# Scalar engine schedule in the attention loop: placement of the next chunk's decay Exp and of the key-norm Sqrt relative to the streamed items

A Trainium2 kernel in raw Bass, reviewed for correctness before it was run.

## The reference

~~~python
import numpy as np
import jax
import jax.numpy as jnp
def _softmax(x, axis=-1):
    return jax.nn.softmax(x, axis=axis)
def _gelu(x):
    return jax.nn.gelu(x, approximate=True)
def _silu(x):
    return jax.nn.silu(x)
def _sigmoid(x):
    return jax.nn.sigmoid(x)
def _layernorm(x, axis=-1, eps=1e-05):
    m = jnp.mean(x, axis=axis, keepdims=True)
    v = jnp.var(x, axis=axis, keepdims=True)
    return (x - m) / jnp.sqrt(v + eps)
def _scatter_add(tgt, idx, src, axis=0):
    return tgt.at[idx].add(src)
def _segment_sum(src, seg, n):
    return jax.ops.segment_sum(src, seg, n)
kernel_name = 'mk_lm_tower_d1_tok_ids1024_r4_af2e3e'
def setup_inputs(seed: int=0):
    np.random.seed(seed)
    _w = jnp.asarray
    def _rec_inputs():
        import jax
        import jax.numpy as jnp
        _rk = jax.random.key(seed)
        x = jax.random.randint(jax.random.fold_in(_rk, 1), (16, 256), 0, 12564, jnp.int32)
        return x
    x = _rec_inputs()
    def _L0_tok_setup():
        import jax, jax.numpy as jnp
        import numpy as np
        NUM_EMBEDDINGS = 50257
        EMBEDDING_DIM = 256
        key = jax.random.key(seed)
        k_x, k_w = jax.random.split(key)
        x = jax.random.randint(k_x, (8, 512), 0, NUM_EMBEDDINGS, dtype=jnp.int32)
        w = jax.random.normal(k_w, (NUM_EMBEDDINGS, EMBEDDING_DIM), dtype=jnp.float32)
        return {'x': x, 'w': w}
    _L0_tok_all = _L0_tok_setup()
    _L0_tok_in = {k: v for k, v in _L0_tok_all.items() if k in ('w',)}
    del _L0_tok_all
    def _L0_attn_setup():
        import jax, jax.numpy as jnp
        import numpy as np
        B, T, D = (2, 512, 256)
        HEAD_DIM, N_HEADS, N_HH, HEAD_V_DIM, CONV_SIZE = (128, 8, 3, 128, 4)
        def _short_conv(x, w):
            cs = w.shape[-1]
            t = x.shape[1]
            xp = jnp.pad(x, ((0, 0), (cs - 1, 0), (0, 0)))
            y = sum((xp[:, i:i + t, :] * w[:, i] for i in range(cs)))
            return jax.nn.silu(y)
        def _l2norm(x, eps=1e-06):
            return x * jax.lax.rsqrt(jnp.sum(x * x, -1, keepdims=True) + eps)
        def _forward(x, Wq, Wk, Wv, Wb, Wa, A_log, dt_bias, conv_q, conv_k, conv_v, Wg, rms_weight, Wo):
            b, t, _ = x.shape
            h, d, dv, nh = (N_HEADS, HEAD_DIM, HEAD_V_DIM, N_HH)
            q = _short_conv(x @ Wq, conv_q).reshape(b, t, h, d)
            k = _short_conv(x @ Wk, conv_k).reshape(b, t, nh, h, d).transpose(0, 1, 3, 2, 4)
            v = _short_conv(x @ Wv, conv_v).reshape(b, t, nh, h, dv).transpose(0, 1, 3, 2, 4)
            beta = 2.0 * jax.nn.sigmoid(x @ Wb).reshape(b, t, nh, h).transpose(0, 1, 3, 2)
            g = -jnp.exp(A_log) * jax.nn.softplus(x @ Wa + dt_bias)
            q = _l2norm(q) * d ** (-0.5)
            k = _l2norm(k)
            def step(S, inp):
                qt, kt, vt, bt, gt = inp
                S = S * jnp.exp(gt)[..., None, None]
                for i in range(nh):
                    ki, vi, bi = (kt[:, :, i], vt[:, :, i], bt[:, :, i])
                    kS = jnp.einsum('bhd,bhde->bhe', ki, S)
                    S = S + bi[..., None, None] * (ki[..., None] * (vi - kS)[:, :, None, :])
                o = jnp.einsum('bhd,bhde->bhe', qt, S)
                return (S, o)
            xs = tuple((jnp.moveaxis(a, 1, 0) for a in (q, k, v, beta, g)))
            S0 = jnp.zeros((b, h, d, dv), x.dtype)
            _, o = jax.lax.scan(step, S0, xs)
            o = jnp.moveaxis(o, 0, 1)
            gate = (x @ Wg).reshape(b, t, h, dv)
            o = o * jax.lax.rsqrt(jnp.mean(o * o, -1, keepdims=True) + 1e-05) * rms_weight
            o = o * jax.nn.silu(gate)
            return o.reshape(b, t, h * dv) @ Wo
        key = jax.random.key(seed)
        ks = jax.random.split(key, 16)
        h, d, dv, nh, cs = (N_HEADS, HEAD_DIM, HEAD_V_DIM, N_HH, CONV_SIZE)
        f = lambda k, shape, s=0.02: jax.random.normal(k, shape, jnp.float32) * s
        return {'x': f(ks[0], (B, T, D), 1.0), 'cos': f(ks[1], (T, d), 1.0), 'sin': f(ks[2], (T, d), 1.0), 'Wq': f(ks[3], (D, h * d)), 'Wk': f(ks[4], (D, h * d * nh)), 'Wv': f(ks[5], (D, h * dv * nh)), 'Wb': f(ks[6], (D, h * nh)), 'Wa': f(ks[7], (D, h)), 'A_log': jnp.log(jax.random.uniform(ks[8], (h,), jnp.float32, 0.5, 8.0)), 'dt_bias': f(ks[9], (h,), 0.1), 'conv_q': f(ks[10], (h * d, cs), 0.5), 'conv_k': f(ks[11], (h * d * nh, cs), 0.5), 'conv_v': f(ks[12], (h * dv * nh, cs), 0.5), 'Wg': f(ks[13], (D, h * dv)), 'rms_weight': jnp.ones((dv,), jnp.float32), 'Wo': f(ks[14], (h * dv, D))}
    _L0_attn_all = _L0_attn_setup()
    _L0_attn_in = {k: v for k, v in _L0_attn_all.items() if k in ('cos', 'sin', 'Wq', 'Wk', 'Wv', 'Wb', 'Wa', 'A_log', 'dt_bias', 'conv_q', 'conv_k', 'conv_v', 'Wg', 'rms_weight', 'Wo')}
    del _L0_attn_all
    def _L0_ffn_setup():
        import math
        import jax, jax.numpy as jnp
        import numpy as np
        NUM_EXPERTS = 8
        CAPACITY_FACTOR = 1.5
        key = jax.random.key(seed)
        ks = jax.random.split(key, 4)
        B, T, D, F, E = (4, 512, 256, 1024, NUM_EXPERTS)
        scale = 0.02
        return {'x': jax.random.normal(ks[0], (B, T, D), dtype=jnp.float32), 'router_w': jax.random.normal(ks[1], (E, D), dtype=jnp.float32) * scale, 'w1': jax.random.normal(ks[2], (E, D, F), dtype=jnp.float32) * scale, 'b1': jnp.zeros((E, F), dtype=jnp.float32), 'w2': jax.random.normal(ks[3], (E, F, D), dtype=jnp.float32) * scale, 'b2': jnp.zeros((E, D), dtype=jnp.float32)}
    _L0_ffn_all = _L0_ffn_setup()
    _L0_ffn_in = {k: v for k, v in _L0_ffn_all.items() if k in ('router_w', 'w1', 'b1', 'w2', 'b2')}
    del _L0_ffn_all
    return {'x': x, 'L0_tok_w': _L0_tok_in['w'], 'L0_attn_cos': _L0_attn_in['cos'], 'L0_attn_sin': _L0_attn_in['sin'], 'L0_attn_Wq': _L0_attn_in['Wq'], 'L0_attn_Wk': _L0_attn_in['Wk'], 'L0_attn_Wv': _L0_attn_in['Wv'], 'L0_attn_Wb': _L0_attn_in['Wb'], 'L0_attn_Wa': _L0_attn_in['Wa'], 'L0_attn_A_log': _L0_attn_in['A_log'], 'L0_attn_dt_bias': _L0_attn_in['dt_bias'], 'L0_attn_conv_q': _L0_attn_in['conv_q'], 'L0_attn_conv_k': _L0_attn_in['conv_k'], 'L0_attn_conv_v': _L0_attn_in['conv_v'], 'L0_attn_Wg': _L0_attn_in['Wg'], 'L0_attn_rms_weight': _L0_attn_in['rms_weight'], 'L0_attn_Wo': _L0_attn_in['Wo'], 'L0_ffn_router_w': _L0_ffn_in['router_w'], 'L0_ffn_w1': _L0_ffn_in['w1'], 'L0_ffn_b1': _L0_ffn_in['b1'], 'L0_ffn_w2': _L0_ffn_in['w2'], 'L0_ffn_b2': _L0_ffn_in['b2']}
def reference(x, L0_tok_w, L0_attn_cos, L0_attn_sin, L0_attn_Wq, L0_attn_Wk, L0_attn_Wv, L0_attn_Wb, L0_attn_Wa, L0_attn_A_log, L0_attn_dt_bias, L0_attn_conv_q, L0_attn_conv_k, L0_attn_conv_v, L0_attn_Wg, L0_attn_rms_weight, L0_attn_Wo, L0_ffn_router_w, L0_ffn_w1, L0_ffn_b1, L0_ffn_w2, L0_ffn_b2):
    import jax
    import jax.numpy as jnp
    def _L0_tok_ref(x, w):
        import jax, jax.numpy as jnp
        import numpy as np
        NUM_EMBEDDINGS = 50257
        EMBEDDING_DIM = 256
        return jnp.take(w, x, axis=0)
    def _L0_attn_ref(x, cos, sin, Wq, Wk, Wv, Wb, Wa, A_log, dt_bias, conv_q, conv_k, conv_v, Wg, rms_weight, Wo):
        import jax, jax.numpy as jnp
        import numpy as np
        B, T, D = (2, 512, 256)
        HEAD_DIM, N_HEADS, N_HH, HEAD_V_DIM, CONV_SIZE = (128, 8, 3, 128, 4)
        def _short_conv(x, w):
            cs = w.shape[-1]
            t = x.shape[1]
            xp = jnp.pad(x, ((0, 0), (cs - 1, 0), (0, 0)))
            y = sum((xp[:, i:i + t, :] * w[:, i] for i in range(cs)))
            return jax.nn.silu(y)
        def _l2norm(x, eps=1e-06):
            return x * jax.lax.rsqrt(jnp.sum(x * x, -1, keepdims=True) + eps)
        def _forward(x, Wq, Wk, Wv, Wb, Wa, A_log, dt_bias, conv_q, conv_k, conv_v, Wg, rms_weight, Wo):
            b, t, _ = x.shape
            h, d, dv, nh = (N_HEADS, HEAD_DIM, HEAD_V_DIM, N_HH)
            q = _short_conv(x @ Wq, conv_q).reshape(b, t, h, d)
            k = _short_conv(x @ Wk, conv_k).reshape(b, t, nh, h, d).transpose(0, 1, 3, 2, 4)
            v = _short_conv(x @ Wv, conv_v).reshape(b, t, nh, h, dv).transpose(0, 1, 3, 2, 4)
            beta = 2.0 * jax.nn.sigmoid(x @ Wb).reshape(b, t, nh, h).transpose(0, 1, 3, 2)
            g = -jnp.exp(A_log) * jax.nn.softplus(x @ Wa + dt_bias)
            q = _l2norm(q) * d ** (-0.5)
            k = _l2norm(k)
            def step(S, inp):
                qt, kt, vt, bt, gt = inp
                S = S * jnp.exp(gt)[..., None, None]
                for i in range(nh):
                    ki, vi, bi = (kt[:, :, i], vt[:, :, i], bt[:, :, i])
                    kS = jnp.einsum('bhd,bhde->bhe', ki, S)
                    S = S + bi[..., None, None] * (ki[..., None] * (vi - kS)[:, :, None, :])
                o = jnp.einsum('bhd,bhde->bhe', qt, S)
                return (S, o)
            xs = tuple((jnp.moveaxis(a, 1, 0) for a in (q, k, v, beta, g)))
            S0 = jnp.zeros((b, h, d, dv), x.dtype)
            _, o = jax.lax.scan(step, S0, xs)
            o = jnp.moveaxis(o, 0, 1)
            gate = (x @ Wg).reshape(b, t, h, dv)
            o = o * jax.lax.rsqrt(jnp.mean(o * o, -1, keepdims=True) + 1e-05) * rms_weight
            o = o * jax.nn.silu(gate)
            return o.reshape(b, t, h * dv) @ Wo
        return _forward(x, Wq, Wk, Wv, Wb, Wa, A_log, dt_bias, conv_q, conv_k, conv_v, Wg, rms_weight, Wo)
    def _L0_ffn_ref(x, router_w, w1, b1, w2, b2):
        import math
        import jax, jax.numpy as jnp
        import numpy as np
        NUM_EXPERTS = 8
        CAPACITY_FACTOR = 1.5
        B, T, D = x.shape
        E = router_w.shape[0]
        N = B * T
        C = max(math.ceil(CAPACITY_FACTOR * N / E), 1)
        x_flat = x.reshape(N, D)
        logits = x_flat @ router_w.T
        probs = jax.nn.softmax(logits, axis=-1)
        chosen_e = jnp.argmax(probs, axis=-1)
        chosen_p = jnp.max(probs, axis=-1)
        onehot = jax.nn.one_hot(chosen_e, E, dtype=jnp.float32)
        pos = jnp.take_along_axis(jnp.cumsum(onehot, axis=0), chosen_e[:, None], axis=1)[:, 0] - 1.0
        pos = pos.astype(jnp.int32)
        kept = pos < C
        pos_c = jnp.clip(pos, 0, C - 1)
        buf = jnp.zeros((E, C, D), dtype=x.dtype).at[chosen_e, pos_c].add(x_flat * kept[:, None].astype(x.dtype))
        h = jax.nn.gelu(jnp.einsum('ecd,edf->ecf', buf, w1) + b1[:, None, :], approximate=False)
        eo = jnp.einsum('ecf,efd->ecd', h, w2) + b2[:, None, :]
        y = eo[chosen_e, pos_c] * (chosen_p * kept.astype(x.dtype))[:, None]
        return y.reshape(B, T, D)
    h = _L0_tok_ref(x, L0_tok_w)
    h = h + _L0_attn_ref(_layernorm(h, axis=-1), L0_attn_cos, L0_attn_sin, L0_attn_Wq, L0_attn_Wk, L0_attn_Wv, L0_attn_Wb, L0_attn_Wa, L0_attn_A_log, L0_attn_dt_bias, L0_attn_conv_q, L0_attn_conv_k, L0_attn_conv_v, L0_attn_Wg, L0_attn_rms_weight, L0_attn_Wo)
    h = h + _L0_ffn_ref(_layernorm(h, axis=-1), L0_ffn_router_w, L0_ffn_w1, L0_ffn_b1, L0_ffn_w2, L0_ffn_b2)
    return h
_drawn_inputs = setup_inputs
def setup_inputs(seed=0):
    import zlib
    import numpy as np
    out = dict(_drawn_inputs(seed))
    spreads = {'L0_attn_rms_weight': (1.0, 0.6), 'L0_ffn_b1': (0.0, 0.8), 'L0_ffn_b2': (0.0, 0.405)}
    factors = {'L0_attn_Wb': 6.601, 'L0_attn_Wa': 8.0, 'L0_attn_A_log': 2.82, 'L0_attn_dt_bias': 32.009}
    for name, (base, spread) in spreads.items():
        noise = np.random.default_rng([zlib.crc32(name.encode()), seed]).standard_normal(out[name].shape)
        drawn = base * np.exp(spread * noise) if base else spread * noise
        out[name] = jnp.asarray(drawn.astype(out[name].dtype))
    for name, factor in factors.items():
        out[name] = (out[name] * factor).astype(out[name].dtype)
    return out
~~~

## The kernel before

This version passed the check below.

Parts that the change does not touch are left out, as marked.

~~~python
from contextlib import ExitStack
import concourse.bass as bass
from concourse import mybir
ALU = mybir.AluOpType
ACT = mybir.ActivationFunctionType
F32 = mybir.dt.float32
BF16 = mybir.dt.bfloat16
I32 = mybir.dt.int32
AX_X = mybir.AxisListType.X
P = 128
B, T, D = 16, 256, 256
N = B * T
H, HD, NH, CS = 8, 128, 3, 4
KD_ = D // P
E, F = 8, 1024
CAP = -(-3 * N // (2 * E))
C = 32
NC_ = T // C
R = NH * C
CB = B * C
IT = H * NC_
LEVELS = 5
TT = 2 * NH + 1
QT = NH
GATE = TT
G_MIN = -104.0
LN_EPS, L2_EPS, RMS_EPS = 1e-5, 1e-6, 1e-5
NT = N // P
TRASH = E * CAP
STREAM = [("c", 0), ("c", 1), ("c", 2), ("c", 3), ("d", 0), ("c", 4), ("c", 5), ("c", 6),
          ("kn", 0), ("kn", 1), ("kn", 2), ("kn", 3), ("vn", 0), ("vn", 1), ("vn", 2), ("vn", 3), ("g", 0)]
FIRST = [s for s in STREAM if s[0] in "dcg"]
N0, NS = len(FIRST), len(STREAM)
N_AFTER = [(1, 1), (1, 1), (1, 1), (1, 0), (0, 0)]
def build(nc, x, w_tok, wq, wk, wv, wb, wa, a_log, dt_bias, conv_q, conv_k, conv_v, wg,
          rms_weight, wo, router_w, w1, b1, w2, b2, out):
    with ExitStack() as ctx:
        def sem(name):
            return ctx.enter_context(nc.semaphore(name))
        h_dram = nc.dram_tensor("h_dram", [N, D], F32, kind="Internal").ap()
        o_dram = nc.dram_tensor("o_dram", [H, P, B, T], F32, kind="Internal").ap()
        xe_dram = nc.dram_tensor("xe_dram", [TRASH + N, D], F32, kind="Internal").ap()
        ye_dram = nc.dram_tensor("ye_dram", [TRASH, D], F32, kind="Internal").ap()
        ident = ctx.enter_context(nc.sbuf_tensor("ident", [P, P], F32))
        with ExitStack() as attn:
            def sb(name, shape, dt=F32):
                return attn.enter_context(nc.sbuf_tensor(name, shape, dt))
# ... lines 48 to 67 left out
        k = {"h2": ctx.enter_context(nc.sbuf_tensor("h2", [P, NT, D], F32)),
             "weight": ctx.enter_context(nc.sbuf_tensor("weight", [P, NT], F32)),
             "slot": ctx.enter_context(nc.sbuf_tensor("slot_of", [P, NT], I32))}
        ex = {"w1": w1, "b1": b1, "w2": w2, "b2": b2, "loaded": [sem(f"d_w{u}") for u in range(2)]}
        for name, shape in (("w1s", [P, 2, KD_, F]), ("w2s", [P, 2, F // P, D]), ("b1s", [P, 2, F // P]),
                            ("b2s", [P, 2, D])):
            ex[name] = ctx.enter_context(nc.sbuf_tensor(name, shape, F32))
# ... lines 75 to 93 left out
def embed(nc, t, head, ident, x, w_tok, wb, wa, a_log, dt_bias, h_dram, xe_dram, sem):
    QN = 4
    QT_ = NT // QN
    with ExitStack() as ctx:
        def sb(name, shape, dt=F32):
            return ctx.enter_context(nc.sbuf_tensor(name, shape, dt))
# ... lines 100 to 119 left out
        pt = ctx.enter_context(nc.psum_tensor("pt", [P, 4, 512], F32))
        pg = ctx.enter_context(nc.psum_tensor("pg", [P, 2, 512], F32))
# ... lines 122 to 286 left out
        def _(act):
# ... lines 288 to 292 left out
            for q in range(QN):
# ... lines 294 to 299 left out
                act.wait_ge(s_var, q + 1)
                act.activation(stat[:, 2, qs], stat[:, 1, qs], ACT.Sqrt, bias=eps_ln[:, :],
                               scale=1.0 / D).then_inc(s_sd, 1)
            for m in range((QN - 1) * QT_ // 2, QN * QT_ // 2):
# ... lines 304 to 348 left out
def attention(nc, t, head, ident, o_dram, sem):
    with ExitStack() as ctx:
        def sb(name, shape, dt=F32):
            return ctx.enter_context(nc.sbuf_tensor(name, shape, dt))
# ... lines 353 to 377 left out
        og = sb("og", [P, CB])
        sm = sb("sm", [R, 6, B])
        sdec = sb("sdec", [P, B])
        tok = sb("tok", [C, 2, B])
        tok2 = sb("tok2", [C, B // 2, C])
        ps = lambda name, shape: ctx.enter_context(nc.psum_tensor(name, shape, F32))
# ... lines 384 to 388 left out
        GW = [wa_, wb_]
        GT = [tb, ta]
        KKB = [wa_, wb_, tb[:, 0, :], tb[:, 1, :]]
        KSB = [tb[:, 0, :], tb[:, 1, :], ta[:, 0, :], ta[:, 1, :]]
        XB = [wa_, wb_, tb[:, 0, :], tb[:, 1, :]]
        SUB = [ta[:, 1, :], wa_, wb_, tb[:, 0, :]]
        o_ps, rms_ps, s_ps = ta[:, 0, :], tb[:, 1, :], ta[:, 1, 0:B]
        S = {n: sem("m_" + n) for n in (
            "item", "item_out", "kkp", "z0t", "qs", "tok", "p2", "zn", "ytt", "ks", "x",
            "o", "su", "rms", "small", "up", "y0", "p2m", "zadd", "r", "state", "halo", "conv", "rr",
            "t1", "sn", "z0", "y", "xo", "silu", "osq", "oqs", "rt", "gtri", "dt", "diag", "qsq",
            "gate", "dsum", "sdn", "u0", "yi", "u0b", "yib", "og", "stored", "passed")}
        S["w"] = head["loaded"]
        W_DMAS = 2 * 8 + 3
        NSM = 9
        NCV = (CS - 1) * TT
        NTOK = 4
# ... lines 406 to 417 left out
                with sp.Fori(0, NC_ - 1) as c:
                    store(h, c, h * NC_ + c)
                load_head(sp, head, h + 1)
                store(h, NC_ - 1, h * NC_ + NC_ - 1)
            with sp.Fori(0, NC_ - 1) as c:
                store(H - 1, c, (H - 1) * NC_ + c)
            load_head(sp, head, 0)
            store(H - 1, NC_ - 1, IT - 1)
            sp.wait_ge(S["stored"], 16 * (IT + 2))
            sp.wait_ge(S["w"], 16 * W_DMAS * (H + 1))
        @block.tensor
        def _(pe):
            def item(kind, a, base, k, it, chunk):
                bank = pj[:, k % 2, :]
                if not (it is None and k < 2):
                    pe.wait_ge(S["item_out"], base + k - 1)
                if kind == "d":
                    pe.wait_ge(S["gtri"], 1 if it is None else it + 2)
                    mm = pe.matmul(bank, t["suf3"][:, :], gtri[:, :, :], start=True, stop=True)
                elif kind in "cg":
                    tile = a if kind == "c" else GATE
                    for h2 in range(KD_):
                        mm = pe.matmul(bank, w_h[:, h2, tile, :], chunk(h2),
                                       start=(h2 == 0), stop=(h2 == KD_ - 1))
                else:
                    src = kq if kind == "kn" else vq
                    for j in range(4):
                        mm = pe.transpose(bank[0:R, j * HD:(j + 1) * HD],
                                          src[:, 4 * a + j, 0:NH, :], ident[:, :])
                mm.then_inc(S["item"], 1)
            def sum_chunk(nxt):
                pe.wait_ge(S["gtri"], nxt + 1)
                pe.matmul(s_ps, t["ones"][0:C, :], gtri[:, :, C - 1], start=True, stop=True
                          ).then_inc(S["dsum"], 1)
            sum_chunk(0)
            pe.wait_ge(S["w"], 16 * W_DMAS)
            for k, (kind, a) in enumerate(FIRST):
                item(kind, a, 0, k, None, lambda h2: t["xnT"][:, h2, 0, :])
            with pe.Fori(0, IT) as it:
                base = it * NS + N0
                nxt = (it + 1) % NC_
                def chunk(h2):
                    return t["xnT"][:, h2, bass.ds(nxt, 1), :].rearrange("p a c -> p (a c)")
                todo = [(k, *s) for k, s in enumerate(STREAM)]
                def stream(n):
                    for _ in range(n):
                        k, kind, a = todo.pop(0)
                        if kind == "c" and a == 0:
                            pe.wait_ge(S["w"], wneed)
                        item(kind, a, base, k, it, chunk)
                wneed = ((it + 1) // NC_ + 1) * (16 * W_DMAS)
                pe.wait_ge(S["state"], it * 4 + 1)
                pe.wait_ge(S["sdn"], it + 1)
                sum_chunk(it + 1)
                pe.wait_ge(S["silu"], (it + 1) * TT)
                for g in range(4):
                    if g == 3:
                        pe.wait_ge(S["rt"], it + 1)
                    else:
                        pe.wait_ge(S["state"], it * 4 + 2 + g)
                    for j in range(4):
                        b = 4 * g + j
                        mm = pe.matmul(KKB[g][0:R, j * P:(j + 1) * P], kq[:, b, 0:NH, :],
                                       kq[:, b, :, :], start=True, stop=True)
                    mm.then_inc(S["kkp"], 1)
                stream(6)
                for g in range(2):
                    if g == 1:
                        stream(3)
                    if g == 0:
                        pe.wait_ge(S["sdn"], it + 2)
                    pe.wait_ge(S["y0"], 2 * it + g + 1)
                    for j in range(8):
                        mm = pe.transpose(GT[g][0:R, j // 4, (j % 4) * P:(j % 4) * P + R],
                                          yt[:, 8 * g + j, :], ident[0:R, 0:R])
                    mm.then_inc(S["z0t"], 1)
                stream(1)
                for lev in range(LEVELS):
                    last = lev == LEVELS - 1
                    for g in range(2):
                        if lev == 0:
                            pe.wait_ge(S["z0"], 2 * it + g + 1)
                        else:
                            pe.wait_ge(S["zadd"], 2 * LEVELS * it + 2 * lev + g - 1)
                        for j in range(8):
                            b = 8 * g + j
                            mm = pe.matmul(GW[g][0:R, j * R // 2:(j + 1) * R // 2], up[0:R, b, 0:NH, :],
                                           lo_hi(zt, lev, 0)[:, b], start=True, stop=True)
                        mm.then_inc(S["p2"], 1)
                    stream(N_AFTER[lev][0])
                    for g in range(2):
                        pe.wait_ge(S["p2m"], 2 * LEVELS * it + 2 * lev + g + 1)
                        if lev > 0:
                            pe.wait_ge(S["y"], 2 * (LEVELS - 1) * it + 2 * lev + g - 1)
                        for j in range(8):
                            b = 8 * g + j
                            if last:
                                lhs, rhs = p2l[:, b, :], lo_hi(yt, lev, 1)[:, b]
                            else:
                                lhs, rhs = yt[:, b, :], p2[:, b, :]
                            mm = pe.matmul(GW[g][0:R, j * R // 2:(j + 1) * R // 2], lhs, rhs,
                                           start=True, stop=True)
                        mm.then_inc(S["zn"], 1)
                    stream(N_AFTER[lev][1])
                    if not last:
                        for g in range(2):
                            pe.wait_ge(S["zadd"], 2 * LEVELS * it + 2 * lev + g + 1)
                            for j in range(8):
                                mm = pe.transpose(GT[g][0:R, j // 4, (j % 4) * P:(j % 4) * P + R],
                                                  zt[:, 8 * g + j, :], ident[0:R, 0:R])
                            mm.then_inc(S["ytt"], 1)
                assert not todo
                for g in range(4):
                    for j in range(4):
                        b = 4 * g + j
                        mm = pe.matmul(KSB[g][:, j * HD:(j + 1) * HD], kq[:, b, :, :],
                                       state[:, b, :], start=True, stop=True)
                    mm.then_inc(S["ks"], 1)
                for g in range(4):
                    if g % 2 == 0:
                        pe.wait_ge(S["zadd"], 2 * LEVELS * it + 2 * LEVELS - 1 + g // 2)
                    pe.wait_ge(S["r"], 4 * it + g + 1)
                    if g >= 2:
                        pe.wait_ge(S["qs"], 4 * it + g - 1)
                    if g == 0:
                        pe.wait_ge(S["zadd"], 2 * LEVELS * (it + 1))
                    for j in range(4):
                        b = 4 * g + j
                        mm = pe.matmul(XB[g][0:R, j * HD:(j + 1) * HD], yt[:, b, :], vs[:, b, :],
                                       start=True, stop=True)
                    mm.then_inc(S["x"], 1)
                pe.wait_ge(S["qs"], 4 * (it + 1))
                pe.wait_ge(S["small"], NSM * (it + 1))
                for g in range(4):
                    pe.wait_ge(S["xo"], 4 * it + g + 1)
                    for j in range(4):
                        b = 4 * g + j
                        mm = pe.matmul(o_ps[:, b * C:(b + 1) * C], xs[:, b, :], up[:, b, NH, :],
                                       start=True, stop=True)
                mm.then_inc(S["o"], 1)
                for g in range(4):
                    for j in range(4):
                        b = 4 * g + j
                        mm = pe.matmul(SUB[g][:, j * HD:(j + 1) * HD], kd[:, b, :], xs[0:R, b, :],
                                       start=True, stop=True)
                    mm.then_inc(S["su"], 1)
                pe.wait_ge(S["oqs"], it + 1)
                pe.matmul(rms_ps, t["one_d"][:, :], osq[:, :], start=True, stop=True).then_inc(S["rms"], 1)
        @block.scalar
        def _(act):
            def item(kind, a, base, k, it):
                bank = pj[:, k % 2, :]
                nxt = 0 if it is None else it + 1
                act.wait_ge(S["item"], base + k + 1)
                if kind == "d":
                    if it is not None:
                        act.wait_ge(S["dt"], it + 1)
                        act.wait_ge(S["small"], NSM * (it + 1))
                    bias = t["start"][:, 0:1] if it is None else t["start"][:, bass.ds(nxt, 1)]
                    ins = act.activation(ed[:, :, :], bank, ACT.Exp, bias=bias)
                elif kind == "c":
                    if a == 0:
                        act.wait_ge(S["halo"], 1 if it is None else it + 2)
                    act.copy(raw[:, a, :, CS - 1:], bank)
                    ins = act.mul(cv[:, a, :, :], bank, cw[:, a, CS - 1:CS])
                elif kind == "g":
                    if it is not None:
                        act.wait_ge(S["gate"], it + 2)
                    ins = act.activation(gate_n[:, :], bank, ACT.Silu)
                elif kind == "kn":
                    if a == 0:
                        act.wait_ge(S["small"], NSM * (it + 1))
                    for j in range(4):
                        b = 4 * a + j
                        ins = act.mul(kd[:, b, :], bank[0:R, j * HD:(j + 1) * HD], sm[:, 3, b:b + 1])
                else:
                    for j in range(4):
                        b = 4 * a + j
                        ins = act.mul(vs[:, b, :], bank[0:R, j * HD:(j + 1) * HD], sm[:, 4, b:b + 1])
                ins.then_inc(S["item_out"], 1)
            def silu(tile, it):
                nxt = 0 if it is None else it + 1
                act.wait_ge(S["conv"], nxt * NCV + (CS - 1) * (tile + 1))
                dst = kq[:, :, tile, :] if tile <= QT else vq[:, :, tile - QT - 1, :]
                act.activation(dst, cv[:, tile, :, :], ACT.Silu).then_inc(S["silu"], 1)
            def chunk_decay(nxt):
                act.wait_ge(S["dsum"], nxt + 1)
                act.activation(sdn[:, :], s_ps, ACT.Exp).then_inc(S["sdn"], 1)
            chunk_decay(0)
            for k, (kind, a) in enumerate(FIRST):
                item(kind, a, 0, k, None)
            for tile in range(TT):
                silu(tile, None)
            with act.Fori(0, IT) as it:
                base = it * NS + N0
                todo = [(k, *s) for k, s in enumerate(STREAM)]
                def stream(n):
                    for _ in range(n):
                        k, kind, a = todo.pop(0)
                        item(kind, a, base, k, it)
                stream(4)
                act.wait_ge(S["small"], NSM * it + 6)
                act.activation(sm[:, 4, :], sm[:, 0, :], ACT.Sqrt).then_inc(S["sn"], 1)
                act.wait_ge(S["sn"], it + 1)
                chunk_decay(it + 1)
                stream(2)
                for g in range(2):
                    if g == 1:
                        stream(3)
                    act.wait_ge(S["z0t"], 2 * it + g + 1)
                    act.copy(zt[:, 8 * g:8 * g + 8, :],
                             GT[g][0:R, :, :].rearrange("p k (j r) -> p (k j) r", r=P)[:, :, 0:R]
                             ).then_inc(S["z0"], 1)
                stream(1)
                for lev in range(LEVELS):
                    stream(N_AFTER[lev][0])
                    stream(N_AFTER[lev][1])
                    if lev < LEVELS - 1:
                        w = 1 << lev
                        for g in range(2):
                            act.wait_ge(S["ytt"], 2 * (LEVELS - 1) * it + 2 * lev + g + 1)
                            src = GT[g][0:R, :, :].rearrange("p k (j m two w) -> p (k j) m two w",
                                                            two=2, w=w, m=P // (2 * w))
                            act.copy(lo_hi(yt, lev, 1)[:, 8 * g:8 * g + 8],
                                     src[:, :, 0:R // (2 * w), 1, :]).then_inc(S["y"], 1)
                for g in range(4):
                    act.wait_ge(S["ks"], 4 * it + g + 1)
                    act.copy(xs[R:, 4 * g:4 * g + 4, :], KSB[g][R:, :]).then_inc(S["qs"], 1)
                for g in range(4):
                    act.wait_ge(S["x"], 4 * it + g + 1)
                    act.copy(xs[0:R, 4 * g:4 * g + 4, :], XB[g][0:R, :]).then_inc(S["xo"], 1)
                act.wait_ge(S["qsq"], 2 * it + 1)
                for tile in range(NH):
                    silu(tile, it)
                act.wait_ge(S["o"], it + 1)
                act.activation(osq[:, :], o_ps, ACT.Square).then_inc(S["osq"], 1)
                for tile in range(NH, TT):
                    silu(tile, it)
                act.wait_ge(S["rms"], it + 1)
                act.activation(rt[:, :], rms_ps, ACT.Sqrt, bias=t["eps_rms"][:, :]).then_inc(S["rt"], 1)
        @block.vector
        def _(dve):
            def halo(keep, n):
                dve.tensor_scalar(raw[:, :, :, 0:CS - 1].rearrange("p t b w -> p (t b) w"),
                                  raw[:, :, :, C:].rearrange("p t b w -> p (t b) w"),
                                  keep, None, ALU.mult).then_inc(S["halo"], 1)
            def conv(tile, it):
                base = 0 if it is None else it * NS + N0
                k = (FIRST if it is None else STREAM).index(("c", tile))
                nxt = 0 if it is None else it + 1
                dve.wait_ge(S["item_out"], base + k + 1)
                for i in range(CS - 2, -1, -1):
                    n = nxt * NCV + (CS - 1) * tile + (CS - 2 - i)
                    if i < CS - 2:
                        dve.wait_ge(S["conv"], n)
                    dve.scalar_tensor_tensor(out=cv[:, tile, :, :], in0=raw[:, tile, :, i:i + C],
                                             scalar=cw[:, tile, i:i + 1], in1=cv[:, tile, :, :],
                                             op0=ALU.mult, op1=ALU.add).then_inc(S["conv"], 1)
            def scale_outputs(n):
                dve.wait_ge(S["rt"], n + 1)
                dve.reciprocal(rt[:, :], rt[:, :]).then_inc(S["rr"], 1)
                dve.wait_ge(S["rr"], n + 1)
                dve.tensor_tensor(rt[:, :], o_ps, rt[:, :], ALU.mult).then_inc(S["t1"], 1)
            dve.memset(p2l[:, :, :], 0.0)
            dve.memset(o_ps, 0.0)
            dve.memset(rt[:, :], 1.0).then_inc(S["rt"], 1)
            dve.memset(state[:, :, :], 0.0).then_inc(S["state"], 4)
            dve.memset(raw[:, :, :, 0:CS - 1], 0.0).then_inc(S["halo"], 1)
            dve.wait_ge(S["w"], 16 * W_DMAS)
            for tile in range(TT):
                conv(tile, None)
            with dve.Fori(0, IT) as it:
                base = it * NSM
                cols = bass.ds(it * B, B)
                dve.wait_ge(S["conv"], NCV * (it + 1))
                halo(t["keep"][:, bass.ds(it + 1, 1)], it)
                dve.tensor_tensor(up[R:, :, NH, :], ed[R:, :, :],
                                  ident[R:, R:].unsqueeze(1).to_broadcast([C, B, C]),
                                  ALU.mult).then_inc(S["small"], 1)
                dve.tensor_copy(sm[:, 5, :], t["neg_eg"][:, cols]).then_inc(S["small"], 1)
                dve.wait_ge(S["state"], 4 * (it + 1))
                dve.wait_ge(S["sdn"], it + 1)
                dve.tensor_scalar(sdec[:, :], sdn[:, :], t["keep"][:, bass.ds(it, 1)], None, ALU.mult
                                  ).then_inc(S["small"], 1)
                for g in range(4):
                    dve.wait_ge(S["kkp"], 4 * it + g + 1)
                    gs = slice(4 * g, 4 * g + 4)
                    dve.tensor_tensor(kkd[:, gs, :], KKB[g][0:R, :].rearrange("p (j r) -> p j r", r=P)[:, :, 0:R],
                                      ident[0:R, 0:R].unsqueeze(1).to_broadcast([R, 4, R]),
                                      ALU.mult).then_inc(S["diag"], 1)
                    if g % 2 == 1:
                        hs = slice(8 * (g // 2), 8 * (g // 2) + 8)
                        dve.wait_ge(S["diag"], 4 * it + g + 1)
                        dve.tensor_reduce(sm[:, 0, hs], kkd[:, hs, :], AX_X, ALU.add).then_inc(S["small"], 1)
                dve.wait_ge(S["small"], base + 5)
                dve.tensor_scalar(sm[:, 0, :], sm[:, 0, :], L2_EPS, None, ALU.add).then_inc(S["small"], 1)
                dve.wait_ge(S["small"], base + 6)
                dve.reciprocal(sm[:, 1, :], sm[:, 0, :]).then_inc(S["small"], 1)
                dve.wait_ge(S["small"], base + 7)
                dve.tensor_tensor(sm[:, 2, :], sm[:, 1, :], t["beta"][:, cols], ALU.mult).then_inc(S["small"], 1)
                dve.wait_ge(S["small"], base + 8)
                dve.tensor_tensor(sm[:, 3, :], sm[:, 2, :], ed[0:R, :, C - 1], ALU.mult).then_inc(S["small"], 1)
                dve.wait_ge(S["dt"], it + 1)
                for g in range(4):
                    for j in range(4):
                        b = 4 * g + j
                        ins = dve.scalar_tensor_tensor(
                            out=up[0:R, b, :, :], in0=KKB[g][0:R, j * P:(j + 1) * P].rearrange(
                                "p (i c) -> p i c", c=C),
                            scalar=sm[:, 2, b:b + 1], in1=dt_[:, b, :, :], op0=ALU.mult, op1=ALU.mult)
                    ins.then_inc(S["up"], 1)
                half = slice(B // 2, B)
                dve.wait_ge(S["up"], 4 * (it + 1))
                dve.tensor_tensor(u0[:, half, :], up[0:R, half, 0:NH, :].rearrange("p b i c -> p b (i c)"),
                                  t["mask0"][:, :].unsqueeze(1).to_broadcast([R, B // 2, R]),
                                  ALU.mult).then_inc(S["u0b"], 1)
                dve.wait_ge(S["u0b"], it + 1)
                dve.tensor_tensor(yt[:, half, :], u0[:, half, :],
                                  ident[0:R, 0:R].unsqueeze(1).to_broadcast([R, B // 2, R]),
                                  ALU.add).then_inc(S["yib"], 1)
                for g in range(2):
                    bs = slice(8 * g, 8 * g + 8)
                    nt = NTOK * (2 * it + g)
                    if g == 0:
                        dve.wait_ge(S["u0"], it + 1)
                    dve.tensor_reduce(tok[:, 0, bs], u0[0:C, bs, C:2 * C], AX_X, ALU.add).then_inc(S["tok"], 1)
                    dve.tensor_reduce(tok[:, 1, bs], u0[C:2 * C, bs, 2 * C:], AX_X, ALU.add
                                      ).then_inc(S["tok"], 1)
                    dve.wait_ge(S["tok"], nt + 2)
                    dve.tensor_tensor(tok[:, 0, bs], tok[:, 0, bs], tok[:, 1, bs], ALU.mult
                                      ).then_inc(S["tok"], 1)
                    dve.wait_ge(S["tok"], nt + 3)
                    dve.tensor_tensor(tok2[:, :, :], tok[:, 0, bs].unsqueeze(2).to_broadcast([C, 8, C]),
                                      ident[0:C, 0:C].unsqueeze(1).to_broadcast([C, 8, C]), ALU.mult
                                      ).then_inc(S["tok"], 1)
                    if g == 1:
                        scale_outputs(it)
                    dve.wait_ge(S["tok"], nt + 4)
                    dve.wait_ge(S["yib" if g == 1 else "yi"], it + 1)
                    dve.tensor_tensor(yt[0:C, bs, 2 * C:], yt[0:C, bs, 2 * C:], tok2[:, :, :],
                                      ALU.add).then_inc(S["y0"], 1)
                conv(0, it)
                for lev in range(LEVELS):
                    last = lev == LEVELS - 1
                    for g in range(2):
                        n = 2 * LEVELS * it + 2 * lev + g + 1
                        dve.wait_ge(S["p2"], n)
                        src = GW[g][0:R, 0:4 * R].rearrange("p (j c) -> p j c", j=8)
                        mask = t["lmask"][:, lev, :].unsqueeze(1).to_broadcast([R, 8, R // 2])
                        if last:
                            w = C // 2
                            dve.tensor_tensor(
                                lo_hi(p2l, lev, 0)[:, 8 * g:8 * g + 8],
                                src.rearrange("p j (m w) -> p j m w", w=w),
                                mask.rearrange("p j (m w) -> p j m w", w=w), ALU.mult).then_inc(S["p2m"], 1)
                        else:
                            dve.tensor_tensor(p2[:, 8 * g:8 * g + 8, :], src, mask,
                                              ALU.mult).then_inc(S["p2m"], 1)
                    if lev < 2:
                        conv(lev * 2 + 1, it)
                    for g in range(2):
                        n = 2 * LEVELS * it + 2 * lev + g + 1
                        dve.wait_ge(S["zn"], n)
                        w = 1 << lev
                        dst = lo_hi(yt, lev, 1) if last else lo_hi(zt, lev, 0)
                        dst = dst[:, 8 * g:8 * g + 8]
                        dve.tensor_tensor(
                            dst, GW[g][0:R, 0:4 * R].rearrange("p (j m w) -> p j m w", j=8, w=w), dst,
                            ALU.add).then_inc(S["zadd"], 1)
                    if lev < 4:
                        conv((2, 4, 5, 6)[lev], it)
                for g in range(4):
                    dve.wait_ge(S["ks"], 4 * it + g + 1)
                    if g == 0:
                        dve.wait_ge(S["item_out"], it * NS + N0 + NS - 1)
                    for j in range(4):
                        b = 4 * g + j
                        ins = dve.scalar_tensor_tensor(
                            out=vs[:, b, :], in0=KSB[g][0:R, j * HD:(j + 1) * HD],
                            scalar=sm[:, 5, b:b + 1], in1=vs[:, b, :], op0=ALU.mult, op1=ALU.add)
                    ins.then_inc(S["r"], 1)
                for g in range(4):
                    dve.wait_ge(S["su"], 4 * it + g + 1)
                    for j in range(4):
                        b = 4 * g + j
                        ins = dve.scalar_tensor_tensor(
                            out=state[:, b, :], in0=state[:, b, :], scalar=sdec[:, b:b + 1],
                            in1=SUB[g][:, j * HD:(j + 1) * HD], op0=ALU.mult, op1=ALU.add)
                    ins.then_inc(S["state"], 1)
            scale_outputs(IT)
        @block.gpsimd
        def _(pool):
            def make_gtri(it):
                g = t["glog"][:, 0:B] if it is None else t["glog"][:, bass.ds((it + 1) * B, B)]
                pool.tensor_tensor(gtri[:, :, :], g.unsqueeze(2).to_broadcast([C, B, C]),
                                   t["tri"][:, :].unsqueeze(1).to_broadcast([C, B, C]),
                                   ALU.mult).then_inc(S["gtri"], 1)
            def make_dt(base, it):
                k = (FIRST if it is None else STREAM).index(("d", 0))
                pool.wait_ge(S["item_out"], base + k + 1)
                if it is not None:
                    pool.wait_ge(S["up"], 4 * (it + 1))
                pool.tensor_tensor(dt_[:, :, :, :], ed[0:R, :, :].unsqueeze(2).to_broadcast([R, B, NH + 1, C]),
                                   t["dmask"][:, :, :].unsqueeze(1).to_broadcast([R, B, NH + 1, C]),
                                   ALU.mult).then_inc(S["dt"], 1)
            def gate_outputs(n):
                pool.wait_ge(S["stored"], 16 * (n + 1))
                pool.wait_ge(S["t1"], n + 1)
                pool.tensor_tensor(og[:, :], rt[:, :], gate[:, :], ALU.mult).then_inc(S["og"], 1)
            make_gtri(None)
            make_dt(0, None)
            pool.memset(gate[:, :], 0.0).then_inc(S["gate"], 1)
            with pool.Fori(0, IT) as it:
                base = it * NS + N0
# ... lines 832 to 870 left out
def project_and_route(nc, k, ex, ident, wo, rms_weight, router_w, h_dram, o_dram, xe_dram, sem):
    G = 4
    NG = NT // G
    GT_ = G * P
    with ExitStack() as ctx:
        def sb(name, shape, dt=F32):
            return ctx.enter_context(nc.sbuf_tensor(name, shape, dt))
# ... lines 878 to 903 left out
        pr = [ctx.enter_context(nc.psum_tensor(f"pr{u}", [P, G, D], F32)) for u in range(2)]
        tp = ctx.enter_context(nc.psum_tensor("tp", [P, KD_, 512], F32))
        lp = ctx.enter_context(nc.psum_tensor("lp", [P, 512], F32))
        cp = ctx.enter_context(nc.psum_tensor("cp", [P, 512], F32))
# ... lines 908 to 974 left out
        def _(pe):
# ... lines 976 to 984 left out
            GROUP_IN = 16 * (H + 1)
# ... lines 986 to 1021 left out
        def _(act):
# ... lines 1023 to 1027 left out
            def body(g, u, more):
                act.wait_ge(s_cen, g + 1)
                act.activation(sq[:, :, :], xc[:, u, :, :], ACT.Square).then_inc(s_sq, 1)
                act.wait_ge(s_var, g + 1)
                act.activation(st[:, 2, :], st[:, 1, :], ACT.Sqrt, bias=eps[:, :],
                               scale=1.0 / D).then_inc(s_sd, 1)
                act.wait_ge(s_tr, g + 1)
# ... lines 1035 to 1039 left out
        def _(dve):
# ... lines 1041 to 1053 left out
            NV = 21
# ... lines 1055 to 1108 left out
def experts(nc, ex, ident, xe_dram, ye_dram, sem):
    JT = CAP // P
    FT = F // P
    HALF = CAP // 2
    with ExitStack() as ctx:
        def sb(name, shape, dt=F32):
            return ctx.enter_context(nc.sbuf_tensor(name, shape, dt))
# ... lines 1116 to 1120 left out
        tp = ctx.enter_context(nc.psum_tensor("d_tp", [P, 2, 512], F32))
        hp = ctx.enter_context(nc.psum_tensor("hp", [P, 4, 512], F32))
        yp = ctx.enter_context(nc.psum_tensor("yp", [P, 2, 512], F32))
# ... lines 1124 to 1127 left out
        NL = 4 * 16
        NTR = KD_ * JT // 4
# ... lines 1130 to 1226 left out
def combine(nc, k, ye_dram, out, sem):
    Q = 4
    QN = NT // Q
    with ExitStack() as ctx:
        yr = ctx.enter_context(nc.sbuf_tensor("yr", [P, NT, D], F32))
# ... lines 1232 to 1258 left out
_INS = ['x', 'L0_tok_w', 'L0_attn_Wq', 'L0_attn_Wk', 'L0_attn_Wv', 'L0_attn_Wb', 'L0_attn_Wa',
# ... lines 1260 to 1262 left out
def kernel(**inputs):
# ... lines 1264 to 1268 left out
    for name in _INS:
        a = np.ascontiguousarray(inputs[name])
        arrays[f"in_{name}"] = a
        args.append(nc.dram_tensor(f"in_{name}", a.shape, mybir.dt.from_np(a.dtype), kind="ExternalInput").ap())
    out = nc.dram_tensor("out_h", (B, T, D), F32, kind="ExternalOutput").ap()
# ... lines 1274 to 1277 left out
~~~

## The change

The Scalar engine alternates between Exp, Sqrt, Silu and copies in every chunk, and each switch of table set costs time. The change computes the next chunk's decay at the top of the trip, as soon as the Vector engine has consumed the old `sdn`, so that this Exp and the Exp of the streamed `d` item are separated only by copies and multiplies. The key-norm Sqrt moves behind the first `zt` copy, still ahead of the `vn` items that use its result. The first six streamed items then run as one block.

~~~diff
--- before.py
+++ after.py
@@ -614,21 +614,22 @@
                 def stream(n):
                     for _ in range(n):
                         k, kind, a = todo.pop(0)
                         item(kind, a, base, k, it)
-                stream(4)
-                act.wait_ge(S["small"], NSM * it + 6)
-                act.activation(sm[:, 4, :], sm[:, 0, :], ACT.Sqrt).then_inc(S["sn"], 1)
-                act.wait_ge(S["sn"], it + 1)
+                act.wait_ge(S["small"], NSM * it + 3)
                 chunk_decay(it + 1)
-                stream(2)
+                stream(6)
                 for g in range(2):
                     if g == 1:
                         stream(3)
                     act.wait_ge(S["z0t"], 2 * it + g + 1)
                     act.copy(zt[:, 8 * g:8 * g + 8, :],
                              GT[g][0:R, :, :].rearrange("p k (j r) -> p (k j) r", r=P)[:, :, 0:R]
                              ).then_inc(S["z0"], 1)
+                    if g == 0:
+                        act.wait_ge(S["small"], NSM * it + 6)
+                        act.activation(sm[:, 4, :], sm[:, 0, :], ACT.Sqrt).then_inc(S["sn"], 1)
+                        act.wait_ge(S["sn"], it + 1)
                 stream(1)
                 for lev in range(LEVELS):
                     stream(N_AFTER[lev][0])
                     stream(N_AFTER[lev][1])
~~~

## The check

The check is the build for the chip, then a run in the instruction-level simulator with its race detector on. The run must end, and the outputs must be finite and agree with the reference within bounds. The ways it can end:

A. it passes
B. a data race: two accesses to the same memory (SBUF, PSUM or DRAM) that nothing orders, a PSUM bank conflict among them
C. a semaphore race: a wait that different increments can meet, or an increment or clear that is not ordered with a wait and can change what the wait sees
D. deadlock or hang: instructions wait on each other for ever, whether the build finds the cycle, the simulator stops, or the run times out
E. NaN or inf turns up in an output or on the way
F. wrong values: finite, but they differ from the reference by more than the check allows
G. a read of memory that was never written or still holds another tile's data, or an access out of bounds
H. the build refuses the kernel: no space, an operand or instruction that the hardware rules do not allow, or a check of the builder such as low-precision accumulation
I. the chip stops the program with an error

## The review, before the run

The change only reorders the Scalar stream, so the questions are which orderings the old positions gave and whether the new waits close a cycle.

**`sdn` overwritten earlier.** `chunk_decay(it + 1)` writes `sdn`; its visible reader is DVE's `dve.tensor_scalar(sdec[:, :], sdn[:, :], ...)`. DVE's `small` increments per trip are `up[R:]` 1, `sm[:, 5]` 2, `sdec` 3, two reductions 4 and 5, the eps add 6, reciprocal 7, `sm[:, 2]` 8, `sm[:, 3]` 9, which matches `NSM = 9`. The new wait `NSM * it + 3` is exactly the `sdec` increment. All nine come from one in-order engine, so nothing else can supply the third. Safe.

**`s_ps` in `ta[:, 1, 0:B]`.** PE writes it in `sum_chunk(it + 1)` after `state >= it * 4 + 1`, so DVE has finished reading `SUB[0]` from that bank. ACT reads it after `dsum >= it + 2`. The next PE write to `ta` is the `GT[1]` transpose, behind `pe.wait_ge(S["sdn"], it + 2)`. The intervening Gram matmuls use `wa_`, `wb_` and `tb`. DVE's `scale_outputs` reads `o_ps`, which is `ta[:, 0, :]`, another bank. Safe.

**Deadlock at the top of the trip.**
- ACT waits for DVE's third `small`. That needs DVE's own `conv` and `state` counts, plus `sdn >= it + 1`, posted in the previous ACT trip or the prologue.
- `state` at 4(it+1) needs the previous trip's `su`, which needs only the previous trip's ACT work.
- `dsum` at it+2 comes before any streamed item in PE's program order, so the old `c0` already implied it. PE needs `sdn >= it + 1` and `gtri >= it + 2` there, nothing from this ACT trip.
- For trip 0, DVE needs the `FIRST` items and `chunk_decay(0)`, both issued before the loop. No cycle.

**Deadlock at the Sqrt.** The Sqrt now follows `z0t` group 0, so nothing leading to `z0t` may need `sn`. `z0t` needs `y0` from DVE, which needs `up`, `dt`, `u0` and `yi`. The only visible wait on `sn` is ACT's own. Most of the Pool loop is not shown. A Pool wait on `sn` ahead of `u0` or `yi` would hang, but those steps work on `up`, masks and the identity, not `sm[:, 4]`. This place deserves the least trust.

**`d` item now before the Sqrt.** It waits for `dt >= it + 1` and `small >= NSM * (it + 1)`. DVE's smalls 7 to 9 read `sm[:, 0..2]`, `beta` and `ed`, never the Sqrt result, so `d` cannot stall on it. When the Sqrt runs, `small` is already past 9·it+6.

**`sm[:, 0]` and `sm[:, 4]`.** `sm[:, 0]` is next written by DVE's reductions in trip it+1. Before that, DVE waits `item_out >= it * NS + N0 + NS - 1`, covering `vn3`, which ACT issues after the Sqrt and its `sn` wait. `sm[:, 4]` is read by the `vn` items at stream positions 12 to 15. The Sqrt runs after position 5, and `act.wait_ge(S["sn"], it + 1)` makes the result visible. The previous trip's `vn` reads are finished through `item_out`, `r` and `x`.

**Stream counts.** 6 + 3 + 1 + 7 = 17 items on ACT, equal to `NS` and to PE's sequence. `pj` ping-pong order is unchanged, and so is the order of `sdn` increments, one per trip.

**Lost orderings.** The `sdn` wait used to imply that `c0` to `c3` and the Sqrt were done. PE still has `item_out` for the `pj` banks and `y0` for the `tb` banks. DVE has the later `item_out`.

**Numerics, shapes and build rules.** Operands and functions are the same, and there is no new allocation. The final trip's extra chunk index is as before.

Chances: A 93%, B 2%, C 1%, D 2%, E 0.5%, F 1%, G 0.3%, H 0.1%, I 0.1%.

Forecast: A

## The result

The version passed the check.

## Which parts matter

Each of these was run through the same check:

- the change without its part at lines 618 to 623 (from `stream(4)`) of the kernel before: passed the check
- the change without its part at lines 631 to 631 (from `stream(1)`) of the kernel before: read memory that it had not written, or went out of bounds ("RuntimeError: Attempt to read data for sbuf tensor sm (id: 65) accessed memory that's uninitialized")

## Why

The change moves two Scalar-engine steps within a trip. It holds because each step still runs after its inputs are ready and before its readers, and no new wait closes a cycle.

**The overwrite of `sdn`.** `chunk_decay(it + 1)` writes `sdn`, and DVE's `dve.tensor_scalar(sdec[:, :], sdn[:, :], ...)` reads the old value. That instruction posts the third `small` of the trip, after `up[R:]` and `sm[:, 5]`. The new `act.wait_ge(S["small"], NSM * it + 3)` is therefore the exact count. The old wait for 6 covered it with room to spare. By the waits shown, waiting for 2 would let ACT overwrite `sdn` while DVE may still read it (not run).

**The place of `chunk_decay`.**
- PE runs `sum_chunk(it + 1)`, the Gram matmuls and `stream(6)`. It then reaches `pe.wait_ge(S["sdn"], it + 2)`, and after that the first transposes that post `z0t`.
- ACT posts that `sdn` at the top of its trip, before `act.wait_ge(S["z0t"], ...)`.
- If `chunk_decay` stood after the `z0t` wait, ACT would wait for transposes that PE issues only after the `sdn` ACT had not yet posted, and both would stop (not run).
- In the shipped order ACT's first wait needs only DVE's third `small`. That in turn needs `conv`, `state` and `sdn >= it + 1`, all posted by the previous trip or the prologue.

**The bank of `s_ps`.** It lies in `ta[:, 1, 0:B]`. PE writes it after `state >= it * 4 + 1`, when DVE has read `SUB[0]`. PE next writes that bank with the `GT[1]` transposes, behind the `sdn >= it + 2` wait. Moving the read earlier only widens that margin.

**The Sqrt and `sm[:, 4]`.** The visible readers are the `vn` items, stream positions 12 to 15. On ACT, positions 0 to 5 run first. The Sqrt follows the group 0 copy, then come positions 6 to 8, 9, and 10 to 16 in the levels. So the write precedes every reader. With the part at line 631 left out, no key-norm Sqrt is left in the loop (the one that writes `rt` remains), and the run stopped on an uninitialised read of `sm`. This agrees with the reading that the moved Sqrt is the only one that feeds the `vn` items.

**The input `sm[:, 0]`.** The eps add posts the sixth `small`, which is what `act.wait_ge(S["small"], NSM * it + 6)` asks for. DVE rewrites `sm[:, 0]` in the next trip, after its own wait on `item_out` for `vn` 3, which ACT issues after the Sqrt.

**The run without the first part.** It kept the old Sqrt and added the new one, so `sn` rose by two per trip against waits of `it + 1`. In trip 0 the wait after the second Sqrt is already met by the first. It still passed. By reading, the item chain also orders the `vn` reads: PE transposes for position 12 only after `item_out` covers position 10, which ACT issues after the second Sqrt. That run also shows the earlier `chunk_decay` is not needed for correctness.

**Not settled.** No run tests the wait for 3 with a smaller number, or the `sn` wait by removing it. Most of the Pool loop is left out, so its waits were checked only by the passing run. The check gives no timings, so any gain is unmeasured.

## On a chip

The simulator pass does not show whether the new order saves time: the Trainium skill's page "ScalarE: Activation LUTs" charges about 2.7 µs for each switch to a different table set, and the new order puts a Sqrt after the two Exps where the old one put it before them. The same page gives Sqrt a loose error budget, in the old order as in the new.

## The review in hindsight

The forecast was right. The deciding step was counting DVE's `small` increments one by one, which showed that `sdec` posts the third, so that "the new wait `NSM * it + 3` is exactly the `sdec` increment". The second was asking what leads to `z0t` and finding that the only visible wait on `sn` is ACT's own. Placing the Sqrt between stream positions 5 and 12 was also right; the run without that part shows that a read of `sm` depends on this Sqrt, though not where it must stand.

One step was credited too narrowly. The review says that the `sn` wait "makes the result visible". The run with two Sqrts per trip passed although the wait after the second one was already met in trip 0. The handshake through `item_out` and `item` gives a second order, which could have been read from `pe.wait_ge(S["item_out"], base + k - 1)`. This did not affect the forecast.

## What to carry to other kernels

When a step moves within one engine's stream, count the producer's increments in program order and check that the new wait number is no lower than the one posted by the last reader of the buffer to be overwritten. Then find the step's own readers by stream position: with the moved Sqrt taken out, its readers met memory that nothing had written. Keep a step that another engine waits for ahead of any wait on that engine's later work. A pass with a wait already satisfied, as in the run with two Sqrts, does not by itself show that the wait is spare: look in the code for another chain of waits that orders the data, as `item_out` and `item` do here.
